# Gated cross-attention followed by a top-2 mixture-of-experts feed-forward layer

A Trainium2 kernel in raw Bass, and a series of changes to it. Each change is traced through the code, then its result is given.

The kernel normalises 2,048 tokens, runs cross-attention over 77 context rows in four blocks of 512 tokens, and then routes each token to two of eight experts. The expert part is one loop of 46 slots of 128 gathered tokens, 23 per batch, in which TensorE, ScalarE and VectorE each work on slots at different stages and slip the last attention block and the routing of batch 1 between them. Each engine has its own unrolled instruction stream, and counting semaphores order the streams against each other; `link` orders dependent steps on one engine. High and low halves of fp32 operands are multiplied separately and summed in PSUM tensors such as `pG`, `pV`, `pM` and `pS`, which several stages share. The sync queue loads inputs and weights, reads expert outputs back into `yc`, and stores finished pairs of tiles.

## The inputs

The reference program's inputs, by name, type and shape:

~~~text
x: float32 [2, 1024, 256]
ctx_1024: float32 [2, 77, 256]
g_xattn: float32 [1]
g_ffn: float32 [1]
L0_xattn_Wq: float32 [256, 256]
L0_xattn_bq: float32 [256]
L0_xattn_Wk: float32 [256, 256]
L0_xattn_bk: float32 [256]
L0_xattn_Wv: float32 [256, 256]
L0_xattn_bv: float32 [256]
L0_xattn_Wo: float32 [256, 256]
L0_xattn_bo: float32 [256]
L0_ffn_router_w: float32 [256, 8]
L0_ffn_w_in: float32 [8, 256, 256]
L0_ffn_b_in: float32 [8, 256]
L0_ffn_w_out: float32 [8, 256, 256]
L0_ffn_b_out: float32 [8, 256]
~~~

## The kernel

This version passes the check below. Parts that the changes do not touch are left out, as marked.

~~~python
from contextlib import ExitStack
import numpy as np
import concourse.bass as bass
from concourse import mybir
F32 = mybir.dt.float32
F32R = mybir.dt.float32r
F16 = mybir.dt.float16
I32 = mybir.dt.int32
U32 = mybir.dt.uint32
ALU = mybir.AluOpType
ACT = mybir.ActivationFunctionType
AX_X = mybir.AxisListType.X
P = 128
BATCH, SEQ, D = 2, 1024, 256
KV, NH, DH = 77, 16, 16
E, TOPK = 8, 2
TOK = BATCH * SEQ
TILES = TOK // P
BLK = 4
BLOCKS = TILES // BLK
BN = BLK * P
HH = NH // 2
HALF = HH * KV
CH = 5
CS = HALF // CH
CLEN = [CS] * (CH - 1) + [HALF - CS * (CH - 1)]
VW = DH + 1
HT = TILES // BATCH
PAIRS = SEQ * TOPK
NT = (PAIRS - E) // P + E
ALL = BATCH * NT
Q = TOPK * HT
XRING = 8
YRING = 4
EPS = 1e-5
def constants():
    p = np.arange(P)
    parts = {
        "ident": np.eye(P),
        "tri": (p[:, None] < p[None, :]),
        "mask_k": (p[:, None] // DH == np.arange(HH)[None, :]),
        "mask_v": np.stack([(CS * k + p)[:, None] // KV == np.arange(HH) for k in range(CH)], 1),
        "iota_p": np.broadcast_to(p, (P, P)),
        "iota_t": np.broadcast_to(np.arange(NT), (P, NT)),
        "iota_e8": np.broadcast_to(np.arange(E) - E, (P, E)),
        "not_first": np.broadcast_to(np.arange(E * HT) % HT != 0, (P, E * HT)),
        "ones_e": np.ones((P, E)),
        "tok1": p[:, None] + P * np.arange(HT)[None, :] + 1,
        "idle": PAIRS + 1 + p[:, None] + P * np.arange(NT)[None, :],
        "ones_a": np.broadcast_to(((p == 0) | (p == 32))[:, None], (P, P)),
        "ones_b": np.broadcast_to(((p == 64) | (p == 96))[:, None], (P, P)),
        "sel": p[:, None] == (HH * np.arange(2)[:, None] + np.arange(HALF) // KV).reshape(1, -1),
    }
    place, cols, at = {}, [], 0
    for name, a in parts.items():
        a = np.asarray(a, np.float32).reshape(P, -1)
        place[name] = (at, at + a.shape[1])
        at += a.shape[1]
        cols.append(a)
    return np.ascontiguousarray(np.concatenate(cols, 1)), place
def build(nc, a, place):
    ctx = ExitStack()
    with ctx:
        early, late = ExitStack(), ExitStack()
        def sb(name, shape, dt, st=ctx):
            return st.enter_context(nc.sbuf_tensor(name, shape, dt))
        def sem(name):
            return ctx.enter_context(nc.semaphore(name))
        n_small = place["sel"][0]
        x_sb = sb("x_sb", [P, TILES, D], F32)
        cst = sb("cst", [P, n_small], F32)
        gates_in = sb("gates_in", [P, 2], F32)
        tg = sb("tg", [P, 2], F32)
        w_hi = [sb(f"w{n}_hi", [P, E * 2 * D], F32R) for n in ("in", "out")]
        w_lo = [sb(f"w{n}_lo", [P, E * 2 * D], F32R) for n in ("in", "out")]
        btab = sb("btab", [P, E * D], F32R)
        ones_a = sb("ones_a", [P, P], F32R)
        ones_b = sb("ones_b", [P, P], F32R)
        tri16 = sb("tri16", [P, 2, P], F16)
        lg = sb("lg", [P, TILES, E], F32)
        zT_hi = sb("zT_hi", [P, 2, BN], F32R)
        zT_lo = sb("zT_lo", [P, 2, BN], F32R)
# ... lines 83 to 93 left out
        veps = sb("veps", [P, 2, BLK], F32)
        half = sb("half", [P, BLK], F32)
        rden = sb("rden", [P, BLK, HH], F32)
        z2T = sb("z2T", [P, 2, BN], F32)
        rw = sb("rw", [P, 2, E], F32)
        z2_sb = sb("z2_sb", [P, BLK, D], F32)
        ptop = sb("ptop", [P, TOPK, TILES], F32)
        src_i = sb("src_i", [P, ALL], U32)
        dst_i = sb("dst_i", [P, ALL], U32)
        ex_i = sb("ex_i", [1, ALL], I32)
        wq_hi = sb("wq_hi", [P, 2, D], F32R, early)
        wq_lo = sb("wq_lo", [P, 2, D], F32R, early)
        z_sb = sb("z_sb", [P, BLK, D], F32, early)
        kT = sb("kT", [P, 2, 2 * KV], F32, early)
        kT_hi = sb("kT_hi", [P, 2, 2 * KV], F32, early)
        kT_lo = sb("kT_lo", [P, 2, 2 * KV], F32, early)
        kb_hi = sb("kb_hi", [P, BATCH, 2, HALF], F32R, early)
        kb_lo = sb("kb_lo", [P, BATCH, 2, HALF], F32R, early)
        sel = sb("sel", [P, 2, HALF], F32R, early)
        qT_hi = sb("qT_hi", [P, 3, BN], F32R, early)
# ... lines 114 to 127 left out
        def mo(name, shape, dt):
            return sb(name, shape, dt, late)
# ... lines 130 to 139 left out
        pos3 = mo("pos3", [P, HT, E], F32)
        seli = mo("seli", [P, TOPK, HT, E], F32)
        pos = mo("pos", [P, Q], F32)
        pos_i = mo("pos_i", [P, Q], I32)
        pa_i = mo("pa_i", [P, Q], I32)
        pb_i = mo("pb_i", [P, Q], I32)
        pa = mo("pa", [P, Q], F32)
        pb = mo("pb", [P, Q], F32)
        nt_i = mo("nt_i", [P, E], I32)
        nt_s = mo("nt_s", [P, E], I32)
        nt = mo("nt", [P, E], F32)
        ends = mo("ends", [P, E], F32)
        starts = mo("starts", [P, E], F32)
        le = mo("le", [1, NT, E], F32)
        ex_f = mo("ex_f", [1, NT], F32)
        hot_b = mo("hot_b", [P, Q, P], F16)
        hot_a = mo("hot_a", [P, Q, NT], F32)
        val_a = mo("val_a", [P, Q, NT], F16)
        tab = mo("tab", [P, 5, NT], F32)
        xg = mo("xg", [P, XRING, D], F32)
        xT_hi = mo("xT_hi", [P, 2, D], F32R)
        xT_lo = mo("xT_lo", [P, 2, D], F32R)
        h_sb = mo("h_sb", [P, 2, D], F32)
        hT_hi = mo("hT_hi", [P, 2, D], F32R)
        hT_lo = mo("hT_lo", [P, 2, D], F32R)
        y_sb = mo("y_sb", [P, YRING, D], F32)
        yc = [mo(f"yc{k}", [P, TILES, D], F32) for k in range(TOPK)]
        late.close()
        def pair(name):
            return ctx.enter_context(nc.psum_tensor(name, [P, 2, 512], F32))
# ... lines 170 to 175 left out
        z_dram = [nc.dram_tensor(f"z_dram{n}", [SEQ, D], F32, kind="Internal").ap() for n in range(BATCH)]
        y_dram = [nc.dram_tensor(f"y_dram{n}", [PAIRS + NT * P, D], F32, kind="Internal").ap()
# ... lines 178 to 208 left out
        def c(name):
            lo, hi = place[name]
            return cst[:, lo:hi]
# ... lines 212 to 216 left out
        def unit(blk, half):
            return (2 * blk + half) % 3
        block = ctx.enter_context(nc.Block())
        @block.sync
        def _(sp):
            def two(w):
                return w.rearrange("(k p) n -> p k n", p=P)
            sp.dma_start(x_sb[:, 0:BLK, :], x_t[0]).then_inc(s_x[0], 16)
            sp.dma_start(ctxT, two(a["ctx_t"])).then_inc(s_ctx, 16)
            sp.dma_start(wk_sb, two(a["wk_t"])).then_inc(s_wk, 16)
            sp.dma_start(cst[:], a["const"][:, 0:n_small]).then_inc(s_cst, 16)
            sp.dma_start(bcol[:], a["bcol"]).then_inc(s_bias, 16)
            sp.dma_start(stage[:, 0, :].rearrange("p (k n) -> p k n", k=2), two(a["wq_t"])).then_inc(s_wq, 16)
            sp.dma_start(wv_sb, two(a["wv_t"])).then_inc(s_wv, 16)
            sp.dma_start(sel_f, a["const"][:, n_small:]).then_inc(s_sel, 16)
            sp.dma_start(x_sb[:, BLK:2 * BLK, :], x_t[1]).then_inc(s_x[1], 16)
            sp.dma_start(stage[:, 1, :].rearrange("p (k n) -> p k n", k=2), two(a["wo_t"])).then_inc(s_wo, 16)
            sp.dma_start(brow[0:1, :], a["bo"]).then_inc(s_brow, 16)
            sp.dma_start(gates_in[:], a["gates"]).then_inc(s_brow, 16)
            sp.dma_start(rw[:], a["router"].rearrange("(k p) e -> p k e", p=P)).then_inc(s_rw, 16)
            for b in range(2, BLOCKS):
                sp.dma_start(x_sb[:, b * BLK:(b + 1) * BLK, :], x_t[b]).then_inc(s_x[b], 16)
            for g in range(2):
                sp.wait_ge(bst_zero, 1)
                if g:
                    sp.wait_ge(bst_used, 1)
                for row, name in ((0, "b_in"), (32, "b_in"), (64, "b_out"), (96, "b_out")):
                    sp.dma_start(z2_sb[row:row + 1, :, :].rearrange("p e d -> p (e d)"),
                                 a[name][:, g * BLK * D:(g + 1) * BLK * D]).then_inc(s_bst[g], 16)
            sp.wait_ge(wq_ready, 1)
            for u in range(2 * E):
                e, which = u // 2, u % 2
                if u == 1:
                    sp.wait_ge(wo_ready, 1)
                    sp.wait_ge(bo_ps, 1)
                if u >= 2:
                    sp.wait_ge(stage_used, u - 1)
                w = a["w_out" if which else "w_in"]
                sp.dma_start(stage[:, u % 2, :].rearrange("p (k n) -> p k n", k=2),
                             w[e].rearrange("(k p) n -> p k n", p=P)).then_inc(s_stage[u % 2], 16)
            for n in range(BATCH):
                for r in range(YRING):
                    sp.wait_ge(s_ys[r], 16 * len(range(r, (n + 1) * NT, YRING)))
                for u in range(n * HT // 2, (n + 1) * HT // 2):
                    for k in range(TOPK):
                        sp.dma_start(yc[k][:, 2 * u:2 * u + 2, :],
                                     y_t[n][k, u - n * HT // 2]).then_inc(s_yc[u], 16)
                for u in range(n * HT // 2, (n + 1) * HT // 2):
                    sp.wait_ge(out_ready, u + 1)
                    sp.dma_start(out_t[u], x_sb[:, 2 * u:2 * u + 2, :]).then_inc(s_out, 16)
            sp.wait_ge(s_out, 16 * TILES // 2)
        @block.gpsimd
        def _(pool):
            step = [0]
            def link(ins):
                step[0] += 1
                ins.then_inc(pool_step, 1)
                pool.wait_ge(pool_step, step[0])
# ... lines 275 to 292 left out
            def key_blocks(b, part, dst, done):
                for h in range(2):
                    nc.gpsimd.tensor_tensor(
                        dst[:, b, h, :].rearrange("p (h n) -> p h n", n=KV),
                        part[:, h, b * KV:(b + 1) * KV].unsqueeze(1).broadcast_to([P, HH, KV]),
                        c("mask_k").unsqueeze(2).broadcast_to([P, HH, KV]), ALU.mult).then_inc(done, 1)
            inv_std(0, 0, var1, rstd1)
            pool.wait_ge(wq_h, 1)
# ... lines 301 to 308 left out
            for n in range(BATCH * CH):
                b, k = n // CH, n % CH
                pool.wait_ge(v_raw, n + 1)
                for h in range(2):
                    last = nc.gpsimd.tensor_tensor(
                        vb5[0:CLEN[k], b, h, k, :, 0:DH],
                        c_sb[0:CLEN[k], n % BLK, h * P:(h + 1) * P].rearrange("p (h w) -> p h w", w=DH),
                        mask_v[0:CLEN[k], k, :].unsqueeze(2).broadcast_to([CLEN[k], HH, DH]), ALU.mult)
                last.then_inc(v_ready, 1)
                if n == 3:
                    inv_std(0, 1, var1, rstd1)
            for b in range(BATCH):
                for h in range(2):
                    last = nc.gpsimd.tensor_copy(vb5[:, b, h, :, :, DH], mask_v)
            last.then_inc(v_ready, 1)
            key_blocks(1, kT_hi, kb_hi, k1_ready)
            key_blocks(1, kT_lo, kb_lo, k1_ready)
# ... lines 326 to 346 left out
            def gather(j):
# ... lines 348 to 354 left out
                if j == 0:
                    pool.wait_ge(s_ps, 2 * CH * BLOCKS)
                pool.indirect_dma_start(
                    out=xg[:, r, :], out_offset=None, in_=z_dram[n],
# ... lines 359 to 378 left out
        def _(act):
# ... lines 380 to 394 left out
            def split_q(b, h):
                act.wait_ge(q_ps, 2 * b + h + 1)
                if 2 * b + h >= 3:
                    act.wait_ge(s_ps, CH * (2 * b + h - 2))
                nc.scalar.activation(qT_hi[:, unit(b, h), :], pG[:, h, :], ACT.Identity,
                                     bias=bcol[:, h:h + 1]).then_inc(q_hi, 1)
            def negate_max(b):
                act.wait_ge(mT_ps, b + 1)
                if b >= 2:
                    act.wait_ge(s_ps, 2 * CH * (b - 1))
                nc.scalar.activation(m_sb[0:NH, b % 2, :], pM[0:NH, 0, :], ACT.Copy,
                                     scale=-1.0).then_inc(m_ready, 1)
# ... lines 407 to 414 left out
            def split_c(b):
                act.wait_ge(cT_ps, b + 1)
                act.wait_ge(q_ps, min(2 * (b + 3), 2 * BLOCKS))
                nc.scalar.activation(zT_hi[:], pG[:], ACT.Copy).then_inc(c_hi, 1)
            def copy_z2(b):
                act.wait_ge(z2T_ps, b + 1)
                if b >= 1:
                    act.wait_ge(lg_ps, b)
                nc.scalar.activation(z2T[:], pL[b][:], ACT.Copy).then_inc(z2T_ready, 1)
                nc.scalar.dma_start(z_t[b // 2][b % 2], z2_sb[:]).then_inc(s_zd[b], 16)
            def router_exp(n):
                act.wait_ge(dif_ready, n + 1)
                nc.scalar.activation(tmp[:], pr[:], ACT.Exp).then_inc(e_ready, 1)
            def take_v(n):
                k = n % CH
                act.wait_ge(v_ps, n + 1)
                if n >= BLK:
                    act.wait_ge(v_ready, n - BLK + 1)
                nc.scalar.activation(c_sb[0:CLEN[k], n % BLK, :], pV[0:CLEN[k], n % 2, 0:D],
                                     ACT.Copy).then_inc(v_raw, 1)
            act.wait_ge(s_bias, 16)
            for b in range(-1, BLOCKS):
# ... lines 437 to 439 left out
                for s in range(2 * CH):
                    if main:
                        if b == 0 and s == 0:
                            act.wait_ge(v_ps, BATCH * CH)
                            act.wait_ge(cst_ready, 1)
                        exp(b, s)
                    if s == 0 and nxt:
                        split_z(b + 1)
                    if s == 1 and b >= 2:
                        copy_z2(b - 2)
                    if s == 1 and b == -1:
                        take_v(0)
                        take_v(1)
                    if s == 3 and b == -1:
                        take_v(2)
                    if s == 2 and nxt:
                        split_q(b + 1, 0)
                    if s == 5 and nxt:
                        split_q(b + 1, 1)
                    if s == 5 and b == -1:
                        for n in range(3, 2 * CH):
                            take_v(n)
                        nc.scalar.activation(tri16[:, 0, :], c("tri"), ACT.Copy)
                        nc.scalar.activation(ones_a[:], c("ones_a"), ACT.Copy)
                        nc.scalar.activation(ones_b[:], c("ones_b"), ACT.Copy)
                        act.wait_ge(s_sel, 16)
                        nc.scalar.activation(sel[:].rearrange("p a n -> p (a n)"), sel_f,
                                             ACT.Copy).then_inc(cst_ready, 1)
                        act.wait_ge(s_wo, 16)
                        nc.scalar.activation(wo_hi[:].rearrange("p k n -> p (k n)"), stage[:, 1, :],
                                             ACT.Copy).then_inc(wo_h, 1)
# ... lines 471 to 498 left out
            for j in range(ALL + 2):
                if j < ALL:
                    gelu(j)
                if 1 <= j <= ALL:
                    h_high(j - 1)
                if j + 2 < ALL:
                    x_high(j + 2)
                if j == 0:
                    copy_z2(2)
                if j == 2:
                    split_c(3)
                if j == 8:
                    copy_z2(3)
                if j == 10:
                    router_exp(1)
        @block.vector
        def _(dve):
            step = [0]
            def link(ins):
                step[0] += 1
                ins.then_inc(dve_step, 1)
                dve.wait_ge(dve_step, step[0])
            def stats(which, src, done):
# ... lines 522 to 533 left out
            def xs(b):
                return x_sb[:, b * BLK:(b + 1) * BLK, :]
# ... lines 536 to 544 left out
            def split_q(b, h):
                dve.wait_ge(q_hi, 2 * b + h + 1)
                u = unit(b, h)
                nc.vector.scalar_tensor_tensor(out=qT_lo[:, u, :], in0=pG[:, h, :], scalar=bcol[:, h:h + 1],
                                               in1=qT_hi[:, u, :].bitcast(F32), op0=ALU.add,
                                               op1=ALU.subtract).then_inc(q_lo, 1)
            def reduce_max(b, h, i):
# ... lines 552 to 554 left out
                for g in range(2):
                    dve.wait_ge(sm_ps, 2 * n + g + 1)
                    nc.vector.tensor_reduce(mx[:, i, h * HH + 4 * g:h * HH + 4 * g + 4],
                                            pM[:, g, 0:4 * KV].rearrange("p (h n) -> p h n", n=KV),
                                            AX_X, ALU.max).then_inc(sm_red, 1)
            def normalise_attention(b, h):
                n = 2 * b + h
                dve.wait_ge(pv_ps, BLK * (n + 1))
                v = pV[:].rearrange("p a (t w) -> p (a t) w", t=2)[:, :, 0:HH * VW].rearrange(
                    "p t (h w) -> p t h w", w=VW)
                link(nc.vector.reciprocal(rden[:], v[:, :, :, DH]))
                if b >= 1 and h == 0:
                    dve.wait_ge(cT_ps, b)
                if n == 0:
                    dve.wait_ge(v_ready, BATCH * CH)
                nc.vector.tensor_tensor(
                    c_sb[:, :, h * P:(h + 1) * P].rearrange("p t (h w) -> p t h w", w=DH),
                    v[:, :, :, 0:DH], rden[:].unsqueeze(3).broadcast_to([P, BLK, HH, DH]),
                    ALU.mult).then_inc(normed, 1)
            def split_c(b):
                dve.wait_ge(c_hi, b + 1)
                nc.vector.tensor_tensor(zT_lo[:], pG[:], zT_hi[:].bitcast(F32), ALU.subtract).then_inc(c_lo, 1)
            def residual(b):
                if b == 0:
# ... lines 579 to 581 left out
                nc.vector.scalar_tensor_tensor(out=x4, in0=pG[:], scalar=tg[:, 0:1], in1=x4,
                                               op0=ALU.mult, op1=ALU.add).then_inc(x1_ready, 1)
            def stats2(b):
                dve.wait_ge(x1_ready, b + 1)
                if b >= 1:
                    dve.wait_ge(rstd2, b)
                stats(1, xs(b), var2)
            def norm2(b):
                if b >= 1:
                    dve.wait_ge(s_zd[b - 1], 16)
                    dve.wait_ge(z2T_ps, b)
                else:
                    dve.wait_ge(bst_used, 2)
                normalise(1, b, xs(b), z2_sb, rstd2, z2_ready)
            def take_logits(b):
                dve.wait_ge(lg_ps, b + 1)
                nc.vector.tensor_copy(lg[:, b * BLK:(b + 1) * BLK, :].rearrange("p t e -> p (t e)"),
                                      pL[b][:, 0, 0:BLK * E]).then_inc(lg_ready, 1)
# ... lines 600 to 611 left out
            for h in range(2):
                nc.vector.tensor_tensor(
                    kb_hi[:, 0, h, :].rearrange("p (h n) -> p h n", n=KV),
                    kT_hi[:, h, 0:KV].unsqueeze(1).broadcast_to([P, HH, KV]),
                    c("mask_k").unsqueeze(2).broadcast_to([P, HH, KV]), ALU.mult).then_inc(kh_ready, 1)
            split_z(0)
            split_q(0, 0)
# ... lines 619 to 637 left out
            def over_e(t):
                return t.unsqueeze(2).broadcast_to([P, HT, E])
            e8 = c("iota_e8").unsqueeze(1).broadcast_to([P, HT, E])
            def softmax_start(n):
                dve.wait_ge(lg_ready, 2 * (n + 1))
                logit = lg[:, n * HT:(n + 1) * HT, :]
                link(nc.vector.tensor_reduce(red1[:], logit, AX_X, ALU.max))
                nc.vector.tensor_tensor(pr[:], logit, over_e(red1[:]), ALU.subtract).then_inc(dif_ready, 1)
            def softmax_end(n):
                dve.wait_ge(e_ready, n + 1)
                link(nc.vector.tensor_reduce(red1[:], tmp[:], AX_X, ALU.add))
                link(nc.vector.reciprocal(red2[:], red1[:]))
                link(nc.vector.tensor_tensor(pr[:], tmp[:], over_e(red2[:]), ALU.mult))
            def choose(n, k):
                hot, top = (m1, m2)[k], ptop[:, k, n * HT:(n + 1) * HT]
                link(nc.vector.tensor_reduce(top, pr[:], AX_X, ALU.max))
                link(nc.vector.tensor_tensor(tmp[:], pr[:], over_e(top), ALU.is_equal))
                link(nc.vector.tensor_tensor(tmp[:], tmp[:], e8, ALU.mult))
                link(nc.vector.tensor_reduce(red1[:], tmp[:], AX_X, ALU.min))
                link(nc.vector.tensor_tensor(hot[:], e8, over_e(red1[:]), ALU.is_equal))
                if k == 0:
                    link(nc.vector.scalar_tensor_tensor(out=pr[:], in0=hot[:], scalar=-2.0, in1=pr[:],
                                                        op0=ALU.mult, op1=ALU.add))
                else:
                    nc.vector.tensor_tensor(m16[:], m1[:], m2[:], ALU.add).then_inc(m_done, 1)
            def count(n):
                dve.wait_ge(rank_ps, n + 1)
                link(nc.vector.tensor_copy(cnt[:], pR[n][:, 1, 0:HT * E].rearrange("p (t e) -> p e t", e=E)))
                link(nc.vector.tensor_tensor_scan(inc[:].rearrange("p e t -> p (e t)"), c("not_first"),
                                                  cnt[:].rearrange("p e t -> p (e t)"), 0.0, ALU.mult, ALU.add))
                nc.vector.tensor_tensor(base[:], inc[:], cnt[:], ALU.subtract)
                link(nc.vector.tensor_scalar(nt_i[:], inc[:, :, HT - 1], float(P - 1), None, ALU.add))
                link(nc.vector.tensor_scalar(nt_s[:], nt_i[:], 7, None, ALU.logical_shift_right))
                link(nc.vector.tensor_copy(nt[:], nt_s[:]))
                link(nc.vector.tensor_tensor_scan(ends[:], c("ones_e"), nt[:], 0.0, ALU.mult, ALU.add))
                link(nc.vector.tensor_tensor(starts[:], ends[:], nt[:], ALU.subtract))
            def place_pairs(n):
                link(nc.vector.scalar_tensor_tensor(out=base[:], in0=starts[:].unsqueeze(2).broadcast_to([P, E, HT]),
                                                    scalar=float(P), in1=base[:], op0=ALU.mult, op1=ALU.add))
                link(nc.vector.tensor_tensor(pos3[:], pR[n][:, 0, 0:HT * E].rearrange("p (t e) -> p t e", e=E),
                                             base[:].rearrange("p e t -> p t e"), ALU.add))
                for k, hot in enumerate((m1, m2)):
                    last = nc.vector.tensor_tensor(seli[:, k, :, :], pos3[:], hot[:], ALU.mult)
                link(last)
                link(nc.vector.tensor_reduce(pos[:], seli[:].rearrange("p k t e -> p (k t) e"), AX_X, ALU.add))
                link(nc.vector.tensor_copy(pos_i[:], pos[:]))
                nc.vector.tensor_scalar(pa_i[:], pos_i[:], 7, None, ALU.logical_shift_right)
                link(nc.vector.tensor_scalar(pb_i[:], pos_i[:], P - 1, None, ALU.bitwise_and))
                nc.vector.tensor_copy(pa[:], pa_i[:])
                link(nc.vector.tensor_copy(pb[:], pb_i[:]))
            def one_hots(n):
                link(nc.vector.tensor_tensor(hot_a[:], c("iota_t").unsqueeze(1).broadcast_to([P, Q, NT]),
                                             pa[:].unsqueeze(2).broadcast_to([P, Q, NT]), ALU.is_equal))
                for k in range(TOPK):
                    sl = slice(k * HT, (k + 1) * HT)
                    nc.vector.tensor_tensor(val_a[:, sl, :], hot_a[:, sl, :],
                                            c("tok1").unsqueeze(2).broadcast_to([P, HT, NT]), ALU.mult)
                for g in range(2):
                    sl = slice(g * HT, (g + 1) * HT)
                    nc.vector.tensor_tensor(hot_b[:, sl, :], c("iota_p").unsqueeze(1).broadcast_to([P, HT, P]),
                                            pb[:, sl].unsqueeze(2).broadcast_to([P, HT, P]),
                                            ALU.is_equal).then_inc(hot_ready, 1)
            def experts(n):
                link(nc.vector.tensor_tensor(le[:], c("iota_t")[0:1, :].unsqueeze(2).broadcast_to([1, NT, E]),
                                             ends[0:1, :].unsqueeze(1).broadcast_to([1, NT, E]), ALU.is_ge))
                link(nc.vector.tensor_reduce(ex_f[:], le[:], AX_X, ALU.add))
                nc.vector.tensor_scalar(ex_i[:, n * NT:(n + 1) * NT], ex_f[:], float(E - 1), None,
                                        ALU.min).then_inc(ex_ready, 1)
            def list_slots(n):
                sl = slice(n * NT, (n + 1) * NT)
                dve.wait_ge(tab_ps, n + 1)
                link(nc.vector.tensor_copy(tab[:, 0:2, :].rearrange("p a n -> p (a n)"), pR[n][:, 0, 0:2 * NT]))
                nc.vector.tensor_scalar(tab[:, 3, :], tab[:, 1, :], 0.0, float(SEQ), ALU.is_gt, ALU.mult)
                link(nc.vector.tensor_tensor(tab[:, 2, :], tab[:, 0, :], tab[:, 1, :], ALU.add))
                nc.vector.tensor_scalar(src_i[:, sl], tab[:, 2, :], -1.0, 0.0, ALU.add, ALU.max)
                link(nc.vector.scalar_tensor_tensor(out=tab[:, 4, :], in0=tab[:, 2, :], scalar=0.0, in1=c("idle"),
                                                    op0=ALU.is_equal, op1=ALU.mult))
                link(nc.vector.tensor_tensor(tab[:, 3, :], tab[:, 3, :], tab[:, 4, :], ALU.add))
                nc.vector.scalar_tensor_tensor(out=dst_i[:, sl], in0=tab[:, 2, :], scalar=-1.0, in1=tab[:, 3, :],
                                               op0=ALU.add, op1=ALU.add).then_inc(idx_ready, 1)
            for b in range(BLOCKS):
                nxt, prev = b + 1 < BLOCKS, b >= 1
# ... lines 720 to 765 left out
            def h_low(j):
                dve.wait_ge(h_hi, j + 1)
                nc.vector.tensor_tensor(hT_lo[:, j % 2, :], pS[:, 1, 0:D], hT_hi[:, j % 2, :].bitcast(F32),
                                        ALU.subtract).then_inc(h_lo, 1)
            def take_y(j):
                dve.wait_ge(y_ps, j + 1)
                if j >= YRING:
                    dve.wait_ge(s_ys[j % YRING], 16 * (j // YRING))
                nc.vector.tensor_copy(y_sb[:, j % YRING, :], pV[:, j % 2, 0:D]).then_inc(y_ready, 1)
            def combine(u):
                dve.wait_ge(s_yc[u], 16 * TOPK)
                for k in range(TOPK):
                    for t in (2 * u, 2 * u + 1):
                        last = nc.vector.scalar_tensor_tensor(
                            out=x_sb[:, t, :], in0=yc[k][:, t, :], scalar=ptop[:, k, t:t + 1],
                            in1=x_sb[:, t, :], op0=ALU.mult, op1=ALU.add)
                    if k == 0:
                        link(last)
                last.then_inc(out_ready, 1)
            def scale_top(n):
                top = ptop[:, :, n * HT:(n + 1) * HT]
                link(nc.vector.tensor_scalar(top, top, tg[:, 1:2], None, ALU.mult))
            x_low(0)
            x_low(1)
            for j in range(ALL + 2):
                if 1 <= j <= ALL:
                    h_low(j - 1)
                if j >= 2:
                    take_y(j - 2)
                if j + 2 < ALL:
                    x_low(j + 2)
                if j == 1:
                    take_logits(2)
                elif j == 2:
                    split_c(3)
                elif j == 4:
                    residual(3)
                elif j == 5:
                    stats2(3)
                elif j == 6:
                    norm2(3)
                elif j == 9:
                    take_logits(3)
                    softmax_start(1)
                elif j == 10:
                    softmax_end(1)
                elif j == 11:
                    choose(1, 0)
                elif j == 12:
                    choose(1, 1)
                elif j == 14:
                    count(1)
                elif j == 15:
                    place_pairs(1)
                elif j == 16:
                    one_hots(1)
                elif j == 18:
                    experts(1)
                    list_slots(1)
                elif j == NT + 7:
                    scale_top(0)
                elif NT + 8 <= j < NT + 8 + HT and j % 2 == 0:
                    combine((j - NT - 8) // 2)
            scale_top(1)
            for u in range(HT // 2, TILES // 2):
                combine(u)
        @block.tensor
        def _(pe):
            def product(out, pairs, extra=None):
                for n, (l, r) in enumerate(pairs):
                    last = nc.tensor.matmul(out, l, r, start=(n == 0), stop=(n == len(pairs) - 1))
                return last
            pe.wait_ge(s_ctx, 16)
            pe.wait_ge(s_wk, 16)
            for h in range(2):
# ... lines 841 to 855 left out
            def make_q(b, h):
                pe.wait_ge(z_lo, 2 * b + 2)
                if b == 0:
                    pe.wait_ge(wq_ready, 1)
                cols = slice(h * P, (h + 1) * P)
                product(pG[:, h, :], [(w[:, k, cols], z[:, k, :]) for k in range(2) for w, z in
                                      ((wq_hi, zq_hi), (wq_hi, zq_lo), (wq_lo, zq_hi))]).then_inc(q_ps, 1)
# ... lines 863 to 880 left out
            def transpose_max(b):
                pe.wait_ge(sm_red, 16 * (b + 1))
                for i in range(BLK):
                    last = nc.tensor.transpose(pM[0:NH, 0, i * P:(i + 1) * P], mx[:, i, :], ident)
                last.then_inc(mT_ps, 1)
# ... lines 886 to 903 left out
            def weigh(b, h, i):
                n = 2 * b + h
                if i == 0:
                    pe.wait_ge(exp_done, 2 * CH * b + CH * (h + 1))
                    if n == 0:
                        pe.wait_ge(v_ready, BATCH * CH + 1)
                        pe.wait_ge(ob_ready, 1)
                    else:
                        pe.wait_ge(normed, n)
                off = (i % 2) * 256
                product(pV[:, i // 2, off:off + HH * VW],
                        [(prob[0:CLEN[k], (h * CH + k) * BN + i * P:(h * CH + k) * BN + (i + 1) * P],
                          vb[0:CLEN[k], b // 2, h, k, :]) for k in range(CH)]).then_inc(pv_ps, 1)
            def transpose_c(b):
                pe.wait_ge(normed, 2 * (b + 1))
                if b == 3:
                    pe.wait_ge(lg_ready, 3)
                pe.wait_ge(q_lo, min(2 * (b + 3), 2 * BLOCKS))
                for k in range(2):
                    for i in range(BLK):
                        last = nc.tensor.transpose(pG[:, k, i * P:(i + 1) * P],
                                                   c_sb[:, i, k * P:(k + 1) * P], ident)
                last.then_inc(cT_ps, 1)
            def project(b):
                pe.wait_ge(c_lo, b + 1)
                if b == 0:
                    pe.wait_ge(ob_ready, 1)
                for i in range(BLK):
                    t = slice(i * P, (i + 1) * P)
                    last = product(pG[:, i // 2, (i % 2) * D:(i % 2 + 1) * D],
                                   [(z[:, k, t], w[:, k, :]) for k in range(2) for z, w in
                                    ((zq_hi, wo_hi), (zq_hi, wo_lo), (zq_lo, wo_hi))]
                                   + [(ones_a[:], obias[:])])
                last.then_inc(o_ps, 1)
            def transpose_z2(b):
                pe.wait_ge(z2_ready, b + 1)
                if b < 2:
                    pe.wait_ge(m_ready, b + 3)
                for k in range(2):
                    for i in range(BLK):
                        last = nc.tensor.transpose(pL[b][:, k, i * P:(i + 1) * P],
                                                   z2_sb[:, i, k * P:(k + 1) * P], ident)
                last.then_inc(z2T_ps, 1)
            def logits(b):
                pe.wait_ge(z2T_ready, b + 1)
                if b == 0:
                    pe.wait_ge(s_rw, 16)
                for i in range(BLK):
                    last = product(pL[b][:, 0, i * E:(i + 1) * E],
                                   [(z2T[:, k, i * P:(i + 1) * P], rw[:, k, :]) for k in range(2)])
                last.then_inc(lg_ps, 1)
            def ranks(n):
                pe.wait_ge(m_done, n + 1)
                m = m16[:].rearrange("p t e -> p (t e)")
                nc.tensor.matmul(pR[n][:, 0, 0:HT * E], tri16[:, 0, :], m, start=True, stop=True)
                nc.tensor.matmul(pR[n][:, 1, 0:HT * E], tri16[:, 1, :], m, start=True,
                                 stop=True).then_inc(rank_ps, 1)
            def slot_list(n):
                for k in range(TOPK):
                    pe.wait_ge(hot_ready, TOPK * n + k + 1)
                    for t in range(HT):
                        last = nc.tensor.matmul(pR[n][:, 0, k * NT:(k + 1) * NT], hot_b[:, k * HT + t, :],
                                                val_a[:, k * HT + t, :], start=(t == 0), stop=(t == HT - 1))
                last.then_inc(tab_ps, 1)
            zq_hi, zq_lo = zT_hi, zT_lo
            def make_v(n):
                b, k = n // CH, n % CH
                if n == 0:
                    pe.wait_ge(rep_ready, 1)
                    pe.wait_ge(s_wv, 16)
                if n >= 2:
                    pe.wait_ge(v_raw, n - 1)
                product(pV[0:CLEN[k], n % 2, 0:D],
                        [(ctx_rep[:, kk, b, k * CS:k * CS + CLEN[k]], wv_sb[:, kk, :])
                         for kk in range(2)]).then_inc(v_ps, 1)
            transpose_z(0)
            make_v(0)
            make_v(1)
            make_q(0, 0)
            make_v(2)
            make_q(0, 1)
# ... lines 985 to 988 left out
            transpose_max(0)
            pe.wait_ge(v_raw, BATCH * CH)
            pe.wait_ge(s_wo, 16)
            pe.wait_ge(s_bias, 16)
            product(pV[0:1, 0, 0:D], [(bcol[:, 4 + k:5 + k], stage[:, 1, k * D:(k + 1) * D])
                                      for k in range(2)]).then_inc(bo_ps, 1)
            for b in range(BLOCKS):
                nxt, prev = b + 1 < BLOCKS, b >= 1
                for s in range(2 * CH):
# ... lines 998 to 1002 left out
                    if prev and s in (1, 2):
                        weigh(b - 1, 1, 2 * s - 2)
                        weigh(b - 1, 1, 2 * s - 1)
                    if b >= 2 and s == 1:
                        transpose_z2(b - 2)
                    if nxt and s == 2:
                        make_q(b + 1, 0)
                    if b >= 2 and s == 2:
                        logits(b - 2)
                    if nxt and 3 <= s <= 8:
                        head_scores(b + 1, (s - 3) // 4, (s - 3) % 4)
                    if nxt and s == 5:
                        make_q(b + 1, 1)
                    if b == BLOCKS - 1 and s == 8:
                        slot_list(0)
                    if prev and s == 8:
                        project(b - 1)
                    if nxt and s == 8:
                        head_scores(b + 1, 1, 2)
                    if nxt and s == 9:
                        transpose_max(b + 1)
                    if s >= 6:
                        weigh(b, 0, s - 6)
                    if prev and s == 6:
                        transpose_c(b - 1)
                    if b == BLOCKS - 1 and s == 6:
                        ranks(0)
            for i in range(BLK):
                weigh(BLOCKS - 1, 1, i)
            def transpose_x(j):
                pe.wait_ge(s_xg[j % XRING], 16 * (j // XRING + 1))
                if j >= 1:
                    pe.wait_ge(x_lo, j)
                else:
                    pe.wait_ge(exp_done, 2 * CH * BLOCKS)
                for k in range(2):
                    last = nc.tensor.transpose(pS[:, 0, k * P:(k + 1) * P],
                                               xg[:, j % XRING, k * P:(k + 1) * P], ident)
                last.then_inc(xT_ps, 1)
# ... lines 1042 to 1049 left out
            def first(j, e):
                pe.wait_ge(x_lo, j + 1)
                if j == 0:
                    pe.wait_ge(idx_ready, 1)
                if j >= 2:
                    pe.wait_ge(h_ready, j - 1)
                layer(pM[:, j % 2, 0:D], xT_hi[:, j % 2, :], xT_lo[:, j % 2, :], 0, e,
                      ones_a).then_inc(h_ps, 1)
            def transpose_h(j):
                pe.wait_ge(h_ready, j + 1)
                if j >= 1:
                    pe.wait_ge(h_lo, j)
                for k in range(2):
                    last = nc.tensor.transpose(pS[:, 1, k * P:(k + 1) * P],
                                               h_sb[:, j % 2, k * P:(k + 1) * P], ident)
                last.then_inc(hT_ps, 1)
            def second(j, e):
# ... lines 1067 to 1069 left out
                if j == 0:
                    pe.wait_ge(normed, 2 * BLOCKS)
                layer(pV[:, j % 2, 0:D], hT_hi[:, j % 2, :], hT_lo[:, j % 2, :], 1, e,
                      ones_b).then_inc(y_ps, 1)
            pe.wait_ge(stage_used, 2 * E)
            pe.wait_ge(bst_used, 2)
            expert = {}
            transpose_x(0)
            transpose_x(1)
            for j in range(ALL + 2):
                if j < ALL:
                    if j % NT == 0:
                        pe.wait_ge(ex_ready, j // NT + 1)
                    expert[j] = nc.tensor.value_load(ex_i[0:1, j:j + 1], min_val=0, max_val=E - 1)
                    first(j, expert[j])
                if 1 <= j <= ALL:
                    transpose_h(j - 1)
                if j >= 2:
                    second(j - 2, expert[j - 2])
                if j + 2 < ALL:
                    transpose_x(j + 2)
                if j == 0:
                    transpose_z2(2)
                elif j == 1:
                    logits(2)
                elif j == 2:
                    transpose_c(3)
                elif j == 4:
                    project(3)
                elif j == 8:
                    transpose_z2(3)
                elif j == 9:
                    logits(3)
                elif j == 14:
                    ranks(1)
                elif j == 17:
                    slot_list(1)
def kernel(**inputs):
    import concourse.bacc as _bacc
    from concourse.bass_utils import run_bass_kernel_spmd as _run
    def rows(name, *shape):
        return np.ascontiguousarray(np.asarray(inputs[name]).reshape(shape))
    def turned(name):
        return np.ascontiguousarray(np.asarray(inputs[name]).T)
    const, place = constants()
    g = [np.asarray(inputs[n]).reshape(1, 1) for n in ("g_xattn", "g_ffn")]
    arrays = {
        "x": rows("x", TOK, D),
# ... lines 1118 to 1123 left out
        "gates": np.ascontiguousarray(np.tile(np.concatenate(g, 1), (P, 1))),
# ... lines 1125 to 1130 left out
    aps = {n: nc.dram_tensor(f"in_{n}", v.shape, mybir.dt.from_np(v.dtype), kind="ExternalInput").ap()
           for n, v in arrays.items()}
    aps["out"] = nc.dram_tensor("out_0", (TOK, D), F32, kind="ExternalOutput").ap()
# ... lines 1134 to 1137 left out
~~~

## The check

Each version is built for the chip and then run in the instruction-level simulator with its race detector on. The run must end, and the outputs must be finite and agree with the reference within bounds. A version can fail by a data race (a PSUM bank conflict among them), a semaphore race, a deadlock, NaN or inf, wrong values, a read of memory that it has not written, or a refusal by the build. The simulator fills memory that was never written with NaN and refuses most reads of bytes that still belong to an earlier tile.

## Change 1, to the kernel above

~~~diff
--- before.py
+++ after.py
@@ -1013,6 +1013,10 @@
                         head_scores(b + 1, (s - 3) // 4, (s - 3) % 4)
                     if nxt and s == 5:
                         make_q(b + 1, 1)
+                    if prev and s == 6:
+                        transpose_c(b - 1)
+                    if b == BLOCKS - 1 and s == 5:
+                        ranks(0)
                     if b == BLOCKS - 1 and s == 8:
                         slot_list(0)
                     if prev and s == 8:
@@ -1023,10 +1027,6 @@
                         transpose_max(b + 1)
                     if s >= 6:
                         weigh(b, 0, s - 6)
-                    if prev and s == 6:
-                        transpose_c(b - 1)
-                    if b == BLOCKS - 1 and s == 6:
-                        ranks(0)
             for i in range(BLK):
                 weigh(BLOCKS - 1, 1, i)
             def transpose_x(j):
@@ -1096,13 +1096,13 @@
                     transpose_c(3)
                 elif j == 4:
                     project(3)
+                elif j == 7:
+                    transpose_z2(3)
                 elif j == 8:
-                    transpose_z2(3)
-                elif j == 9:
                     logits(3)
-                elif j == 14:
+                elif j == 12:
                     ranks(1)
-                elif j == 17:
+                elif j == 15:
                     slot_list(1)
 def kernel(**inputs):
     import concourse.bacc as _bacc
~~~

The change reorders TensorE work: `transpose_c` and `ranks(0)` are issued earlier in the block loop, and `transpose_z2(3)`, `logits(3)`, `ranks(1)` and `slot_list(1)` earlier in the expert loop. Two things are to be checked: whether `m_done` can reach `ranks(0)` at step 5 without later TensorE work, and whether `hot_ready` can reach `slot_list(1)` at `j == 15` without later TensorE work.

`ranks(0)` waits `pe.wait_ge(m_done, n + 1)`, a count of 1. That increment ends `choose(0, 1)`, which works on what `softmax_start(0)` began after `dve.wait_ge(lg_ready, 2 * (n + 1))`, so on two `lg_ps`. The second belongs to `logits(1)`, which TensorE issues in the last block at step 2. The data behind `m_done` rests on no TensorE work after step 5.

`slot_list(1)` first waits for `hot_ready` at 2 + 0 + 1 = 3. Each `one_hots` call adds two, so the third comes from `one_hots(1)`, which VectorE issues at `elif j == 16:`. In that trip VectorE first issues `h_low(15)`, which waits for `h_hi` at 16 and reads the `pS[:, 1, 0:D]` that `transpose_h(15)` fills. `take_y(14)` follows and needs `y_ps` at 15.

TensorE issues `transpose_h(15)` and `second(14)` in its own trip 16. Its trip 15 ends in `slot_list(1)`, so `hot_ready` stays at 2 and `y_ps` at 14. Each queue waits for work queued behind the other's wait: a deadlock.

Verdict: it deadlocks.

Result: the version deadlocked.

~~~text
DeadlockException: Deadlock detected!
simulate(): machine quiescent with 38 timeline(s) still parked — deadlock:
  core 0 I-1031: parked on SemWait { wait: SyncWait { sync_type: semaphore, id: 208, ant_name: Some("h_ps"), wait_mode: sem_ge_imm, wait_value: Some(17), wait_reg: None }, receive_overhead_ns: 4 }
  core 0 I-113: parked on SemWait { wait: SyncWait { sync_type: semaphore, id: 130, ant_name: Some("s_ys0"), wait_mode: sem_ge_imm, wait_value: Some(96), wait_reg: None }, receive_overhead_ns: 0 }
  core 0 I-1941: parked on SemWait { wait: SyncWait { sync_type: semaphore, id: 211, ant_name: Some("h_hi"), wait_mode: sem_ge_imm, wait_value: Some(16), wait_reg: None }, receive_overhead_ns: 7 }
[cut]
~~~

## Change 2, to the kernel above

~~~diff
--- before.py
+++ after.py
@@ -30,6 +30,8 @@
 NT = (PAIRS - E) // P + E
 ALL = BATCH * NT
 Q = TOPK * HT
+PACK = 8
+WORDS = -(-NT // PACK)
 XRING = 8
 YRING = 4
 EPS = 1e-5
@@ -45,6 +47,7 @@
         "iota_e8": np.broadcast_to(np.arange(E) - E, (P, E)),
         "not_first": np.broadcast_to(np.arange(E * HT) % HT != 0, (P, E * HT)),
         "ones_e": np.ones((P, E)),
+        "bits": np.broadcast_to(float(E) ** (np.arange(WORDS * PACK) % PACK), (P, WORDS * PACK)),
         "tok1": p[:, None] + P * np.arange(HT)[None, :] + 1,
         "idle": PAIRS + 1 + p[:, None] + P * np.arange(NT)[None, :],
         "ones_a": np.broadcast_to(((p == 0) | (p == 32))[:, None], (P, P)),
@@ -100,7 +103,7 @@
         ptop = sb("ptop", [P, TOPK, TILES], F32)
         src_i = sb("src_i", [P, ALL], U32)
         dst_i = sb("dst_i", [P, ALL], U32)
-        ex_i = sb("ex_i", [1, ALL], I32)
+        ex_i = sb("ex_i", [1, BATCH * WORDS], I32)
         wq_hi = sb("wq_hi", [P, 2, D], F32R, early)
         wq_lo = sb("wq_lo", [P, 2, D], F32R, early)
         z_sb = sb("z_sb", [P, BLK, D], F32, early)
@@ -150,8 +153,9 @@
         nt = mo("nt", [P, E], F32)
         ends = mo("ends", [P, E], F32)
         starts = mo("starts", [P, E], F32)
-        le = mo("le", [1, NT, E], F32)
-        ex_f = mo("ex_f", [1, NT], F32)
+        le = mo("le", [1, WORDS * PACK, E], F32)
+        word = mo("word", [1, WORDS], F32)
+        ex_f = mo("ex_f", [1, WORDS * PACK], F32)
         hot_b = mo("hot_b", [P, Q, P], F16)
         hot_a = mo("hot_a", [P, Q, NT], F32)
         val_a = mo("val_a", [P, Q, NT], F16)
@@ -698,11 +702,15 @@
                                             pb[:, sl].unsqueeze(2).broadcast_to([P, HT, P]),
                                             ALU.is_equal).then_inc(hot_ready, 1)
             def experts(n):
-                link(nc.vector.tensor_tensor(le[:], c("iota_t")[0:1, :].unsqueeze(2).broadcast_to([1, NT, E]),
-                                             ends[0:1, :].unsqueeze(1).broadcast_to([1, NT, E]), ALU.is_ge))
+                count = WORDS * PACK
+                link(nc.vector.tensor_tensor(le[:], c("iota_p")[0:1, 0:count].unsqueeze(2).broadcast_to([1, count, E]),
+                                             ends[0:1, :].unsqueeze(1).broadcast_to([1, count, E]), ALU.is_ge))
                 link(nc.vector.tensor_reduce(ex_f[:], le[:], AX_X, ALU.add))
-                nc.vector.tensor_scalar(ex_i[:, n * NT:(n + 1) * NT], ex_f[:], float(E - 1), None,
-                                        ALU.min).then_inc(ex_ready, 1)
+                link(nc.vector.scalar_tensor_tensor(out=ex_f[:], in0=ex_f[:], scalar=float(E - 1),
+                                                    in1=c("bits")[0:1, :], op0=ALU.min, op1=ALU.mult))
+                link(nc.vector.tensor_reduce(word[:], ex_f[:].rearrange("p (a b) -> p a b", b=PACK), AX_X,
+                                             ALU.add))
+                nc.vector.tensor_copy(ex_i[:, n * WORDS:(n + 1) * WORDS], word[:]).then_inc(ex_ready, 1)
             def list_slots(n):
                 sl = slice(n * NT, (n + 1) * NT)
                 dve.wait_ge(tab_ps, n + 1)
@@ -1078,9 +1086,13 @@
             transpose_x(1)
             for j in range(ALL + 2):
                 if j < ALL:
-                    if j % NT == 0:
-                        pe.wait_ge(ex_ready, j // NT + 1)
-                    expert[j] = nc.tensor.value_load(ex_i[0:1, j:j + 1], min_val=0, max_val=E - 1)
+                    n, l = j // NT, j % NT
+                    if l == 0:
+                        pe.wait_ge(ex_ready, n + 1)
+                    if l % PACK == 0:
+                        packed = nc.tensor.value_load(ex_i[0:1, n * WORDS + l // PACK:n * WORDS + l // PACK + 1],
+                                                    min_val=0, max_val=E ** PACK - 1)
+                    expert[j] = (packed >> (3 * (l % PACK))) & (E - 1)
                     first(j, expert[j])
                 if 1 <= j <= ALL:
                     transpose_h(j - 1)
~~~

The change packs the expert numbers of eight slots into one word of `ex_i`, and TensorE loads one word per eight slots and extracts each number by shift and mask. Two things are to be checked: whether every sum in `word` is exact in fp32 and in range, and whether `expert[j - 2]` still decodes from its own word when `second` uses it after a new `packed` load.

`PACK` is 8 and `WORDS` is 3, so `le` covers 24 slots. Each count in `ex_f` is cut by `ALU.min` to at most 7 and multiplied by `bits`, 8^0 to 8^7. A word is at most 7 · (1 + 8 + … + 8^7) = 16,777,215, and every partial sum is an integer no larger. The Trainium skill's VectorE page gives fp32 compute, exact for integers below 2^24 = 16,777,216. The sum is kept in F32 `word`; `tensor_copy` then converts it, and `max_val=E ** PACK - 1` is the same bound.

`experts(n)` writes words 3n to 3n + 2 in the instruction that increments `ex_ready`. TensorE waits for n + 1 at `l == 0` and loads at l = 0, 8 and 16.

`expert[j]` is an expression on the value that `packed` named at slot j, and rebinding the name leaves it alone. At j = 8 and 9, `second` uses word 0 shifted by 18 and 21. The version it starts from already uses `expert[j - 2]` after two newer `value_load` calls, so loaded values outlive later loads.

Verdict: it passes the check.

Result: the version passed the check.

## Change 3, to the kernel above

~~~diff
--- before.py
+++ after.py
@@ -67,6 +67,7 @@
         def sem(name):
             return ctx.enter_context(nc.semaphore(name))
         n_small = place["sel"][0]
+        ex_i = sb("ex_i", [1, BATCH, NT + 1], I32)
         x_sb = sb("x_sb", [P, TILES, D], F32)
         cst = sb("cst", [P, n_small], F32)
         gates_in = sb("gates_in", [P, 2], F32)
@@ -100,7 +101,6 @@
         ptop = sb("ptop", [P, TOPK, TILES], F32)
         src_i = sb("src_i", [P, ALL], U32)
         dst_i = sb("dst_i", [P, ALL], U32)
-        ex_i = sb("ex_i", [1, ALL], I32)
         wq_hi = sb("wq_hi", [P, 2, D], F32R, early)
         wq_lo = sb("wq_lo", [P, 2, D], F32R, early)
         z_sb = sb("z_sb", [P, BLK, D], F32, early)
@@ -701,7 +701,7 @@
                 link(nc.vector.tensor_tensor(le[:], c("iota_t")[0:1, :].unsqueeze(2).broadcast_to([1, NT, E]),
                                              ends[0:1, :].unsqueeze(1).broadcast_to([1, NT, E]), ALU.is_ge))
                 link(nc.vector.tensor_reduce(ex_f[:], le[:], AX_X, ALU.add))
-                nc.vector.tensor_scalar(ex_i[:, n * NT:(n + 1) * NT], ex_f[:], float(E - 1), None,
+                nc.vector.tensor_scalar(ex_i[:, n, 0:NT], ex_f[:], float(E - 1), None,
                                         ALU.min).then_inc(ex_ready, 1)
             def list_slots(n):
                 sl = slice(n * NT, (n + 1) * NT)
@@ -772,16 +772,18 @@
                 if j >= YRING:
                     dve.wait_ge(s_ys[j % YRING], 16 * (j // YRING))
                 nc.vector.tensor_copy(y_sb[:, j % YRING, :], pV[:, j % 2, 0:D]).then_inc(y_ready, 1)
-            def combine(u):
-                dve.wait_ge(s_yc[u], 16 * TOPK)
+            def combine(t):
+                b = t // BLK
+                if t % BLK == 0:
+                    dve.wait_ge(s_yc[b], 16 * TOPK)
                 for k in range(TOPK):
-                    for t in (2 * u, 2 * u + 1):
-                        last = nc.vector.scalar_tensor_tensor(
-                            out=x_sb[:, t, :], in0=yc[k][:, t, :], scalar=ptop[:, k, t:t + 1],
-                            in1=x_sb[:, t, :], op0=ALU.mult, op1=ALU.add)
+                    last = nc.vector.scalar_tensor_tensor(
+                        out=x_sb[:, t, :], in0=yc[k][:, t, :], scalar=ptop[:, k, t:t + 1],
+                        in1=x_sb[:, t, :], op0=ALU.mult, op1=ALU.add)
                     if k == 0:
                         link(last)
-                last.then_inc(out_ready, 1)
+                if t % BLK == BLK - 1:
+                    last.then_inc(out_ready, 1)
             def scale_top(n):
                 top = ptop[:, :, n * HT:(n + 1) * HT]
                 link(nc.vector.tensor_scalar(top, top, tg[:, 1:2], None, ALU.mult))
@@ -804,31 +806,31 @@
                     stats2(3)
                 elif j == 6:
                     norm2(3)
-                elif j == 9:
+                elif j == 8:
                     take_logits(3)
                     softmax_start(1)
+                elif j == 9:
+                    softmax_end(1)
                 elif j == 10:
-                    softmax_end(1)
+                    choose(1, 0)
                 elif j == 11:
-                    choose(1, 0)
+                    choose(1, 1)
                 elif j == 12:
-                    choose(1, 1)
+                    count(1)
+                elif j == 13:
+                    place_pairs(1)
                 elif j == 14:
-                    count(1)
-                elif j == 15:
-                    place_pairs(1)
+                    one_hots(1)
                 elif j == 16:
-                    one_hots(1)
-                elif j == 18:
                     experts(1)
                     list_slots(1)
-                elif j == NT + 7:
+                elif j == NT + 6:
                     scale_top(0)
-                elif NT + 8 <= j < NT + 8 + HT and j % 2 == 0:
-                    combine((j - NT - 8) // 2)
+                elif NT + 7 <= j < NT + 7 + HT:
+                    combine(j - NT - 7)
             scale_top(1)
-            for u in range(HT // 2, TILES // 2):
-                combine(u)
+            for t in range(HT, TILES):
+                combine(t)
         @block.tensor
         def _(pe):
             def product(out, pairs, extra=None):
@@ -972,7 +974,7 @@
                     pe.wait_ge(rep_ready, 1)
                     pe.wait_ge(s_wv, 16)
                 if n >= 2:
-                    pe.wait_ge(v_raw, n - 1)
+                    pe.wait_ge(v_ready, n - 1)
                 product(pV[0:CLEN[k], n % 2, 0:D],
                         [(ctx_rep[:, kk, b, k * CS:k * CS + CLEN[k]], wv_sb[:, kk, :])
                          for kk in range(2)]).then_inc(v_ps, 1)
@@ -1078,9 +1080,15 @@
             transpose_x(1)
             for j in range(ALL + 2):
                 if j < ALL:
-                    if j % NT == 0:
-                        pe.wait_ge(ex_ready, j // NT + 1)
-                    expert[j] = nc.tensor.value_load(ex_i[0:1, j:j + 1], min_val=0, max_val=E - 1)
+                    n, l = j // NT, j % NT
+                    if l == 0:
+                        pe.wait_ge(ex_ready, n + 1)
+                    if l % 4 == 0:
+                        group = range(j, min(j + 4, (n + 1) * NT))
+                        _, regs = nc.values_load_multi_w_load_instructions(
+                            ex_i[0:1, n, l:l + len(group)], engines=[mybir.EngineType.PE],
+                            min_val=0, max_val=E - 1)
+                        expert.update(zip(group, regs))
                     first(j, expert[j])
                 if 1 <= j <= ALL:
                     transpose_h(j - 1)
~~~

The change loads expert numbers in groups of up to four, makes `combine` work per tile, issues VectorE's batch-1 routing steps earlier, and has `make_v` wait on `v_ready`. Two things are to be checked: whether `rank_ps` can reach `count(1)` at `j == 12` without later VectorE work, and whether `combine`'s use of `s_yc` and `out_ready` matches what the sync queue increments and awaits.

`count(1)` opens with `dve.wait_ge(rank_ps, n + 1)`, a count of 2. `ranks` adds one per call, and TensorE issues `ranks(1)` at `elif j == 14:`. Ahead of it in that trip stands `transpose_h(13)`, whose `pe.wait_ge(h_lo, j)` asks for 13. VectorE adds one to `h_lo` per `h_low(j - 1)`; through its trip 12 it has issued `h_low(0)` to `h_low(11)`, which makes twelve. The thirteenth, `h_low(12)`, opens trip 13, behind `count(1)`. VectorE waits for TensorE's `ranks(1)`, and TensorE waits in front of it for VectorE's `h_low(12)`. Neither can move.

The sync queue adds 32 to each `s_yc[u]` for tiles 2u and 2u + 1, and awaits `out_ready` up to 8. `combine(t)` waits on `s_yc[t // 4]` for four tiles, so tiles 2 and 3 are read after `s_yc[0]` alone, and `out_ready` would end at 4. This second fault begins at VectorE's trip NT + 7 = 30. VectorE has already stopped in trip 12, so the deadlock is met first.

Verdict: it deadlocks.

Result: the version deadlocked.

~~~text
DeadlockException: Deadlock detected!
simulate(): machine quiescent with 17 timeline(s) still parked — deadlock:
  Core 0: PE waits for DVE, DVE waits for PE.
  Core 0: PE is stuck at I-4149 (Matmult, kernel.py:1065): h_lo (Sem212) is 12 and must be >= 13. DVE I-1903 (TensorTensor, ke
~~~

## Change 4, to the kernel above

~~~diff
--- before.py
+++ after.py
@@ -67,6 +67,7 @@
         def sem(name):
             return ctx.enter_context(nc.semaphore(name))
         n_small = place["sel"][0]
+        ex_i = sb("ex_i", [1, BATCH, NT + 1], I32)
         x_sb = sb("x_sb", [P, TILES, D], F32)
         cst = sb("cst", [P, n_small], F32)
         gates_in = sb("gates_in", [P, 2], F32)
@@ -100,7 +101,6 @@
         ptop = sb("ptop", [P, TOPK, TILES], F32)
         src_i = sb("src_i", [P, ALL], U32)
         dst_i = sb("dst_i", [P, ALL], U32)
-        ex_i = sb("ex_i", [1, ALL], I32)
         wq_hi = sb("wq_hi", [P, 2, D], F32R, early)
         wq_lo = sb("wq_lo", [P, 2, D], F32R, early)
         z_sb = sb("z_sb", [P, BLK, D], F32, early)
@@ -701,7 +701,7 @@
                 link(nc.vector.tensor_tensor(le[:], c("iota_t")[0:1, :].unsqueeze(2).broadcast_to([1, NT, E]),
                                              ends[0:1, :].unsqueeze(1).broadcast_to([1, NT, E]), ALU.is_ge))
                 link(nc.vector.tensor_reduce(ex_f[:], le[:], AX_X, ALU.add))
-                nc.vector.tensor_scalar(ex_i[:, n * NT:(n + 1) * NT], ex_f[:], float(E - 1), None,
+                nc.vector.tensor_scalar(ex_i[:, n, 0:NT], ex_f[:], float(E - 1), None,
                                         ALU.min).then_inc(ex_ready, 1)
             def list_slots(n):
                 sl = slice(n * NT, (n + 1) * NT)
@@ -1078,9 +1078,15 @@
             transpose_x(1)
             for j in range(ALL + 2):
                 if j < ALL:
-                    if j % NT == 0:
-                        pe.wait_ge(ex_ready, j // NT + 1)
-                    expert[j] = nc.tensor.value_load(ex_i[0:1, j:j + 1], min_val=0, max_val=E - 1)
+                    n, l = j // NT, j % NT
+                    if l == 0:
+                        pe.wait_ge(ex_ready, n + 1)
+                    if l % 4 == 0:
+                        group = range(j, min(j + 4, (n + 1) * NT))
+                        _, regs = nc.values_load_multi_w_load_instructions(
+                            ex_i[0:1, n, l:l + len(group)], engines=[mybir.EngineType.PE],
+                            min_val=0, max_val=E - 1)
+                        expert.update(zip(group, regs))
                     first(j, expert[j])
                 if 1 <= j <= ALL:
                     transpose_h(j - 1)
~~~

The change moves `ex_i` to the first SBUF allocation, pads each batch's row by one entry, and loads expert numbers into TensorE registers in groups of up to four. Two things are to be checked: whether each group load reads only entries of `ex_i` that `experts` wrote before `ex_ready`, and whether `expert[j - 2]` keeps its value for `second` after the next group is loaded.

`experts(n)` writes `ex_i[:, n, 0:NT]`, entries 0 to 22 of a 24-entry row, in the one instruction that carries `ex_ready`. The Trainium skill's PSUM page states that an increment attached to an engine instruction fires on its completion. TensorE waits for n + 1 at `l == 0`, ahead of every load of that batch. Groups start at l = 0, 4, 8, 12, 16 and 20. `min(j + 4, (n + 1) * NT)` cuts the last one to slots 20 to 22, so its slice ends before the pad entry 23. Batch 1 is written to row 1, apart from the row 0 entries still being loaded.

`expert.update(zip(group, regs))` stores one value per slot, and the groups do not overlap, so no key is set twice. At j = 4 the second group is loaded; `second(2)` and, a trip later, `second(3)` then take values from the first call's own list. At j = 23, slots 21 and 22 are held beside 23 to 26. At most 4 + 2 = 6 values are in use. The kernel above already uses `expert[j - 2]` after two newer `value_load` calls, so loaded values outlive later loads.

Verdict: it passes the check.

Result: the version passed the check.
